# A change to a kernel

A Trainium2 kernel in Tile. Each change is traced through the code before it is run; then its result is given, and at the end why.

## The kernel

This version passes the check below. Parts that the changes do not touch are left out, as marked.

~~~python
from contextlib import ExitStack
import concourse.bass as bass
import concourse.tile as tile
from concourse import mybir
from concourse._compat import with_exitstack
F32 = mybir.dt.float32
BF = mybir.dt.bfloat16
I32 = mybir.dt.int32
AF = mybir.ActivationFunctionType
ALU = mybir.AluOpType
AX = mybir.AxisListType
PSUM = bass.MemoryType.PSUM
DRAM = bass.MemoryType.DRAM
HEADS = 8
# ... lines 15 to 20 left out
def general_path(ctx: ExitStack, tc: tile.TileContext, x, src, dst, edge_attr,
                              edge_weight, Wq, bq, Wk, bk, Wv, bv, Wo, bo, lam, out):
    nc = tc.nc
    N, F = x.shape
    E = src.shape[0]
    P = 128
    NH = -(-N // P)
    NREST = N - (NH - 1) * P
    NPART, NFIN = 14, 7
# ... lines 30 to 32 left out
    B = 4
# ... lines 34 to 40 left out
    consts = ctx.enter_context(tc.tile_pool(name="consts", bufs=1))
    dram = ctx.enter_context(tc.tile_pool(name="dram", bufs=1, space=DRAM))
    q_table = dram.tile([NH * P, F], F32, name="q_table")
# ... lines 44 to 52 left out
    nc.vector.tensor_scalar(ident_hi, ident, float(P), None, op0=ALU.mult)
# ... lines 54 to 57 left out
    slots = consts.tile([P, P], BF, name="slots")
    nc.gpsimd.iota(slots, pattern=[[1, P]], base=0, channel_multiplier=0,
                   allow_small_or_imprecise_dtypes=True)
# ... lines 61 to 72 left out
    for lo in range(0, NH, NPART):
        hi = min(lo + NPART, NH - 1)
# ... lines 75 to 87 left out
    with tc.tile_pool(name="wload", bufs=2) as wload, \
            tc.tile_pool(name="wps", bufs=2, space=PSUM) as wps:
        for w, to in ((Wq, wqv[:, 0, :]), (Wv, wqv[:, 1, :]), (Wk, wk), (Wo, wo)):
            w_in = wload.tile([P, F], F32, name="w_in")
            nc.sync.dma_start(w_in, w)
            w_ps = wps.tile([P, F], F32, name="w_ps")
            nc.tensor.transpose(w_ps, w_in, ident)
            nc.scalar.copy(to, w_ps)
    edges = tc.alloc_tile_pool(name="edges", bufs=1)
# ... lines 97 to 105 left out
    with tc.tile_pool(name="prep", bufs=1) as prep:
# ... lines 107 to 135 left out
    with tc.tile_pool(name="node", bufs=2) as node, \
            tc.tile_pool(name="node_ps", bufs=2, space=PSUM) as node_ps, \
            tc.tile_pool(name="hist", bufs=4) as hist, \
            tc.tile_pool(name="hist_ps", bufs=1, space=PSUM) as hist_ps:
        for lo in range(0, NH, NPART):
# ... lines 141 to 149 left out
            for i in range(NPART):
# ... lines 151 to 155 left out
                hT = node.tile([P, P], F32, name="hT", bufs=3)
# ... lines 157 to 176 left out
        before = hist.tile([P, 1], F32, name="before", bufs=1)
        nc.vector.tensor_copy(before, before_ps)
        nc.vector.tensor_scalar(end, upto, before, None, op0=ALU.add)
        nc.vector.tensor_sub(start, end, degree)
    def to_rows(pool, at, shape, name):
        p = shape[0]
        a = pool.tile([P] + shape[1:], I32, name=name + "_a")
        b = pool.tile([P] + shape[1:], I32, name=name + "_b")
        c = pool.tile([P] + shape[1:], I32, name=name + "_c")
        nc.vector.tensor_scalar(a[:p], at, P - 1, 4, op0=ALU.bitwise_and, op1=ALU.logical_shift_left)
        nc.vector.tensor_scalar(b[:p], at, 7, C - 1, op0=ALU.logical_shift_right, op1=ALU.bitwise_and)
        nc.vector.tensor_scalar(c[:p], at, 11, 11, op0=ALU.logical_shift_right,
                                op1=ALU.logical_shift_left)
        nc.vector.tensor_tensor(a[:p], a[:p], b[:p], op=ALU.bitwise_or)
        nc.vector.tensor_tensor(a[:p], a[:p], c[:p], op=ALU.bitwise_or)
        return a
    with tc.tile_pool(name="work", bufs=3) as work, \
            tc.tile_pool(name="tables", bufs=3) as tables, \
            tc.tile_pool(name="edge_ps", bufs=1, space=PSUM) as edge_ps:
        whole = edge_attr[:J * P, :].rearrange("(p j) f -> p j f", p=P)
        table = start
        for j, nb, p in groups:
            ea = work.tile([P, B, F], F32, name="ea", bufs=4)
# ... lines 200 to 203 left out
            qq = work.tile([P, B, 2, F], F32, name="qq", bufs=4)
# ... lines 205 to 225 left out
            at = work.tile([P, 2, B], F32, name="at")
# ... lines 227 to 230 left out
                same = work.tile([P, P], F32, name="same", bufs=2)
# ... lines 232 to 240 left out
            place = work.tile([P, B], I32, name="place")
            nc.vector.tensor_add(place[:p, :nb], at[:p, 0, :nb], at[:p, 1, :nb])
            row = to_rows(work, place[:p, :nb], [p, nb], "row")
            eT_ps = edge_ps.tile([P, B, P], F32, name="eT_ps", bufs=2)
# ... lines 245 to 248 left out
            k_ps = edge_ps.tile([P, B, F], F32, name="k_ps", bufs=2)
            nc.tensor.matmul(k_ps[:p, :nb, :], ones[:, :p], bk_row[:, :nb, :], start=True, stop=False)
            for b in range(nb):
                nc.tensor.matmul(k_ps[:p, b, :], eT[:, b, :p], wk, start=False, stop=(b == nb - 1))
            prod = work.tile([P, B, 3, F], F32, name="prod", bufs=2)
            nc.vector.tensor_mul(prod[:p, :nb, 0:2, :], qq[:p, :nb, :, :],
                                 k_ps[:p, :nb, None, :].to_broadcast([p, nb, 2, F]))
            nc.vector.tensor_mul(prod[:p, :nb, 2, :], qq[:p, :nb, 0, :], qq[:p, :nb, 1, :])
            line = work.tile([P, B, R], F32, name="line")
# ... lines 258 to 260 left out
            nc.scalar.copy(line[:p, :nb, ATT], att[:p, j:j + nb])
            nc.scalar.copy(line[:p, :nb, DST:],
                           dst_f[:p, j:j + nb, None].to_broadcast([p, nb, R - DST]))
            for b in range(nb):
                put = nc.gpsimd.indirect_dma_start(
                    out=ordered, out_offset=bass.IndirectOffsetOnAxis(ap=row[:p, b:b + 1], axis=0),
# ... lines 267 to 270 left out
    W = 512
    NB = W // P
    lists = ordered.rearrange("(g s e c) r -> s e g (c r)", g=4, s=NS, e=P)
    kept = states.rearrange("(g s e c) r -> s e g c r", g=4, s=NS, e=P)
    with tc.tile_pool(name="scan", bufs=2) as scan, \
            tc.tile_pool(name="scan_ps", bufs=2, space=PSUM) as scan_ps, \
            tc.tile_pool(name="back_ps", bufs=2, space=PSUM) as back_ps:
        last_d, last_m, last_den, last_num = None, None, None, None
        for s in range(NS):
            ls = scan.tile([P, 4, C, R], F32, name="ls", bufs=3)
            nc.sync.dma_start(ls.rearrange("p g c r -> p g (c r)"), lists[s])
            for c0 in range(0, C, NB):
# ... lines 283 to 302 left out
                else:
                    nc.scalar.copy(d[:, 0:1], last_d)
                    nc.scalar.copy(m[:, 0:1], last_m)
                nc.scalar.copy(d[:, 1:], d_ps)
# ... lines 307 to 330 left out
                for i, t in enumerate((m[:, 1:], den, num)):
# ... lines 332 to 335 left out
                    nc.scalar.copy(ts[:, :, :, i, :].rearrange("p g b r -> p b g r"), t_ps)
                nc.sync.dma_start(kept[s, :, :, c0:c0 + NB, :].rearrange("e g c r -> e g (c r)"),
                                  ts.rearrange("p g b i r -> p g (b i r)"))
    with tc.tile_pool(name="ends", bufs=1) as ends, \
            tc.tile_pool(name="fin", bufs=2) as fin, \
            tc.tile_pool(name="fin_ps", bufs=2, space=PSUM) as fin_ps:
# ... lines 342 to 344 left out
        some = ends.tile([P, NH], F32, name="some")
        nc.vector.tensor_scalar(some, degree, 0.0, None, op0=ALU.is_gt)
# ... lines 347 to 355 left out
        rows = to_rows(ends, spot, [P, 4, NH], "rows")
        for lo in range(0, NH, NFIN):
            st = fin.tile([P, NFIN, 4, 3 * R], F32, name="st", bufs=3)
            for i in range(NFIN):
                for g in range(4):
                    nc.gpsimd.indirect_dma_start(
                        out=st[:, i, g, :], out_offset=None, in_=states,
                        in_offset=bass.IndirectOffsetOnAxis(ap=rows[:, g, lo + i:lo + i + 1], axis=0))
# ... lines 364 to 399 left out
            for i in range(0, NFIN, B):
# ... lines 401 to 404 left out
                hT = fin.tile([P, B, P], F32, name="hT")
                nc.scalar.copy(hT[:, :nb], h_ps[:, :nb])
                o_ps = fin_ps.tile([P, B, F], F32, name="o_ps")
                nc.tensor.matmul(o_ps[:, :nb, :], ones, bo_row[:, :nb, :], start=True, stop=False)
                for b in range(nb):
                    nc.tensor.matmul(o_ps[:, b, :], hT[:, b, :], wo, start=False, stop=(b == nb - 1))
                o = fin.tile([P, B, F], F32, name="o")
                nc.scalar.copy(o[:, :nb], o_ps[:, :nb])
# ... lines 413 to 415 left out
            hi = min(lo + NFIN, NH - 1)
            nc.sync.dma_start(node_rows(out, lo, hi), y[:, :hi - lo, :])
# ... lines 418 to 420 left out
def ordered_path(ctx: ExitStack, tc: tile.TileContext, flag, x, src, dst, edge_attr, edge_weight,
                 Wq, bq, Wk, bk, Wv, bv, Wo, bo, lam, out):
    nc = tc.nc
    N, F = x.shape
    E = src.shape[0]
    P = 128
    NI = -(-N // P)
    NP = P * NI
    BE, JN = 512, 4
    NB = -(-E // BE)
    S = 5
    T = (NB + S - 1) // S
    G = T - 1
    RB = 4
    RW = NB // RB
    RC = RB * BE
    EL = E - (NB - 1) * BE
    assert S * G + 1 == NB and NB % RB == 0 and EL % JN == 0
    W = 42
    K3 = 3 * W
    H3 = 3 * HEADS
    R = S * H3
    HEAD = 64
    NU, CU = NI // 2, 7
# ... lines 445 to 454 left out
        of = parts_of(u)
        t = -(-(UN * (u + 1) + NEAR - START * of[0]) // RATE)
        return t + 2 if len(of) == 1 and t < T else None
    def first_use(g):
        lo, hi = g * JN * P, (g + 1) * JN * P
        return min((t for t in range(G) for s in range(S)
                    if START * s + RATE * t - NEAR < hi and START * s + RATE * t + NEAR + W > lo),
# ... lines 462 to 470 left out
    assert all((t - 2) * S + 2 > (2 * i + 2) * S for i, (t, g) in enumerate(in_loop))
    dram = ctx.enter_context(tc.tile_pool(name="dram", bufs=1, space=DRAM))
    q_table = dram.tile([NP, F], F32, name="q_table")
    q3_table = dram.tile([3 * NP, F], BF, name="q3_table")
    rel_d = dram.tile([NB, BE], BF, name="rel_d")
    FB = HEAD + BE
    far_d = dram.tile([(NB + 1) * FB], BF, name="far_d")
    sums = [dram.tile([NP, 2, 2 * H3], F32, name=f"sums{i}") for i in range(S)]
    pinned = {}
    def pin(inst):
        engine = str(inst.ins.engine)
        if engine in pinned:
            tc.add_manual_dep(inst.ins, pinned[engine], mybir.DependencyInfo(
                mybir.DependencyClass.NoSync, mybir.DependencyReason.DATA), reason="in order")
        pinned[engine] = inst.ins.name
        return inst
    consts = ctx.enter_context(tc.tile_pool(name="consts", bufs=1))
    jp = consts.tile([P, P], I32, name="jp")
    pin(nc.gpsimd.iota(jp, pattern=[[1, P]], base=0, channel_multiplier=-1))
    ident = consts.tile([P, P], F32, name="ident")
    pin(nc.vector.tensor_scalar(ident, jp, 0.0, None, op0=ALU.is_equal))
# ... lines 492 to 500 left out
    pin(nc.gpsimd.iota(threes, pattern=[[3, W]], base=0, channel_multiplier=-1,
                   allow_small_or_imprecise_dtypes=True))
    nc.vector.tensor_scalar(threes, threes, 0.0, None, op0=ALU.is_le)
    nc.vector.tensor_reduce(third, threes, AX.X, ALU.add)
    before = consts.tile([P, 1], F32, name="before")
# ... lines 506 to 519 left out
    blank = jp.bitcast(F32)[:, :2 * 2 * H3]
# ... lines 521 to 524 left out
    minus_b = consts.tile([P, P], BF, name="minus_b")
    nc.vector.tensor_scalar(minus_b, ident, -1.0, None, op0=ALU.mult)
    shows = consts.tile([K4, JN, S, W], BF, name="shows")
    ends_t = [consts.tile([K4, P], BF, name=f"ends_t{i}") for i in range(2)]
    for to in ends_t:
# ... lines 530 to 533 left out
    LOOK, QQ, RAW, SOON, DRAIN = 26, 28, 24, 3, 12
    FIRST, REST = 3, 5
    AHEAD, IDX, EDGES = LOOK + FIRST, 8, 5
    ends_ab = consts.tile([P, REST * JN, 2, 2 * H3], F32, name="ends_ab")
    spare = ends_ab.rearrange("p n i c -> p (n i c)")
    firsts = spare[:, :FIRST * JN * F].rearrange("p (g j f) -> g p j f", g=FIRST, j=JN)
    base_f = spare[0:1, :T * S].rearrange("o (t s) -> o t s", s=S)
# ... lines 541 to 543 left out
    gath = edges.enter_context(tc.tile_pool(name="gath", bufs=QQ))
    load = edges.enter_context(tc.tile_pool(name="load", bufs=2))
    sources = {}
    def load_sources(t, of=slice(0, S)):
# ... lines 548 to 559 left out
        lo = t if t < G else t - 1
        return lo, slice(0, S * G) if t < G else slice(1, S * G + 1)
    def fetch(t):
        if t >= T:
            return
        at, part = block_rows(t)
        relb = None
        if t < G:
            relb = load.tile([K3, S, BE], BF, name="relb")
            pin(nc.sync.dma_start(relb, rel_d[part].rearrange("(s b) e -> s b e", b=G)
                                  [None, :, at, :].to_broadcast([K3, S, BE])))
        if t % 2 == 0:
# ... lines 572 to 574 left out
            of = bass.AP(far_d.tensor, far_d.offset + lo, [[G * FB, S], [0, H3], [1, n * FB]])
            pin(nc.sync.dma_start(fars[t // 2][:, :n].rearrange("r b f -> r (b f)"), of))
        far = fars[t // 2][:, t % 2]
        to = [mybir.EngineType.SP] if t < G - 1 else [mybir.EngineType.SP, mybir.EngineType.Activation]
# ... lines 579 to 585 left out
    def fetch_rows(t, of=range(S)):
        if t >= G:
            return
        if 0 in of:
            st[t]["win"] = load.tile([K3, S, F], BF, name="win")
        for s in of:
            pin(nc.sync.dma_start(st[t]["win"][:, s, :],
                                  q3_table[bass.ds(base_v[t][s] * 3, K3), :]))
    def fetch_edges(g):
        if g < end and g % S in EA:
            n = EA[g % S]
            ea = load.tile([P, n, JN * F], F32, name=f"ea_{n}", bufs=1)
            for i in range(n):
                eas[g + i] = ea[:, i]
            pin(nc.sync.dma_start(
                ea, edge_attr[:end * BE, :].rearrange("(s b p j) f -> p s b (j f)", s=S, b=G, p=P)
                [:, g % S:g % S + n, g // S, :]))
    ohs = {}
    def one_hots(g):
        if g < end:
            oh = ohs[g] = load.tile([K3, BE], BF, name="oh", bufs=5)
            d = st[g // S]["relb"][:, g % S, :]
            pin(nc.scalar.activation(d, d, AF.Abs, bias=before[:K3]))
            pin(nc.scalar.activation(oh, d, AF.Relu, bias=1.0, scale=-1.0))
    raw = {k: consts.tile([P, RAW, JN], F32, name=f"raw_{k}") for k in ("inv", "shift")}
    def gather(g, held=None):
        if g < end:
            qq = qqs[g] = firsts[g] if g < FIRST else gath.tile([P, JN, F], F32, name="qq")
            for j in range(JN):
                rows = pin(nc.gpsimd.indirect_dma_start(
                    out=qq[:, j, :], out_offset=None, in_=x if g < RAW else q_table,
# ... lines 617 to 619 left out
                if held is not None:
                    tc.add_manual_dep(rows.ins, held, mybir.DependencyInfo(
# ... lines 622 to 633 left out
        at = s * G * BE
# ... lines 635 to 637 left out
        n = min(T, (E - at) // BE)
        pin(nc.sync.dma_start(tops[:, :n, s:s + 1],
                              dst[None, at + BE - 1:at + (n - 1) * BE + BE:BE, None]))
    few = {}
    def fetch_few():
        few["i"] = consts.tile([2 * EL, 1], I32, name="few_i")
# ... lines 644 to 658 stand in the diff
        to = to.rearrange("p (u k) f -> p u (k f)", k=2)
        full = min(lo + n, NU - 1) - lo
        if full < n:
            pin(nc.gpsimd.memset(to[96:, full:, :], 0.0))
            pin(q.dma_start(to[:LAST, full, :],
                            x[(NU - 1) * 2 * P:, :].rearrange("(p k) f -> p (k f)", k=2)))
        pin(q.dma_start(to[:, :full, :], units(x, lo, full, F)))
    now = {}
# ... lines 667 to 677 left out
        pin(nc.scalar.activation(of, sq, AF.Sqrt, bias=eps, scale=1.0 / F))
# ... lines 679 to 682 left out
    with tc.tile_pool(name="prep", bufs=1) as prep, \
            tc.tile_pool(name="node", bufs=2) as node, \
            tc.tile_pool(name="prep_ps", bufs=2, space=PSUM) as prep_ps, \
            tc.tile_pool(name="node_ps", bufs=3, space=PSUM) as node_ps:
# ... lines 687 to 702 left out
        def load_x(of):
            for g, n in of:
                n = len(range(g * JN, min(NI, (g + n) * JN)))
                nodes_in(xq[:, g * JN:g * JN + n, :], g * 2, n // 2, nc.sync)
        load_x(runs[:1])
        load_sources(0, slice(1, S))
        pin(nc.sync.dma_start(w_in[:, 0, :], Wq))
        load_x(runs[1:2])
        load_x(runs[2:8])
        load_sources(1)
        load_x(runs[8:])
# ... lines 714 to 736 left out
        def turn_edges(of, to, which=range(RB)):
# ... lines 738 to 747 left out
            return prep.tile([P, RC], BF, name="of", tag="of")[:RW]
        due = places.bitcast(F32)
        pin(nc.gpsimd.iota(due, pattern=[[RATE, T], [START, S]], base=0, channel_multiplier=0,
                           allow_small_or_imprecise_dtypes=True))
        def near_due():
            offset = prep.tile([1, T, S], F32, name="offset", tag="terms")
# ... lines 754 to 759 left out
        def cast_dst():
            pin(nc.scalar.copy(dst_f, dst_r))
# ... lines 762 to 782 left out
        def store_far():
            rows = far_d[:NB * FB].rearrange("(r a e) -> r a e", a=RB, e=FB)
            pin(nc.sync.dma_start(rows[:, :, HEAD:], got["cuts"].rearrange("r (a e) -> r a e", a=RB)))
            pin(nc.sync.dma_start(rows[:, :, :HEAD], got["heads"]))
# ... lines 787 to 789 left out
        def turn_w(i, to):
            w_ps = prep_ps.tile([P, F], F32, name="t_ps")
            pin(nc.tensor.transpose(w_ps, w_in[:, i, :], ident))
            pin(nc.scalar.copy(to, w_ps))
# ... lines 794 to 812 left out
        def turn_h(p):
            n = len(tiles_of(p))
            h_ps = node_ps.tile([P, JN, P], F32, name="h_ps")
            for b, i in enumerate(tiles_of(p)):
                pin(nc.tensor.transpose(h_ps[:, b, :], xq[:, i, :], ident))
            hT = hTs[p] = node.tile([P, JN, P], F32, name="hT", bufs=2)
            pin(nc.scalar.copy(hT[:, :n], h_ps[:, :n]))
        def nodes_q(p):
            n, g = len(tiles_of(p)), order[p]
            q_ps = node_ps.tile([P, JN, F], F32, name="q_ps")
# ... lines 823 to 827 left out
            pin(nc.sync.dma_start(units(q_table, g * 2, n // 2, F),
                                  q.rearrange("p (u k) f -> p u (k f)", k=2)))
            del hTs[p]
# ... lines 831 to 833 left out
        def term_1(i):
            q3s[i] = node.tile([P, JN, 3, F], BF, name="q3", bufs=2)
            pin(nc.scalar.copy(q3s[i][:, :, 0, :], q_of(i)))
        def term_2(i):
            rest = rests[i] = prep_ps.tile([P, JN, F], F32, name="t_ps")
            pin(nc.tensor.matmul(rest, ident, q_of(i), start=True, stop=False))
            pin(nc.tensor.matmul(rest, minus_b, q3s[i][:, :, 0, :], start=False, stop=True))
            pin(nc.scalar.copy(q3s[i][:, :, 1, :], rest))
        def term_3(i):
            q3 = q3s.pop(i)
            pin(nc.vector.tensor_sub(q3[:, :, 2, :], rests.pop(i), q3[:, :, 1, :]))
# ... lines 845 to 848 left out
        raw["hT"], raw["q"] = {}, {}
        def raw_measure(lo, hi, g):
            if g == lo:
                now["stats"] = node.tile([P, 4 * JN, 6], F32, name="raw_stats", bufs=1)
            for j in range(JN):
                pin(nc.vector.bn_stats(now["stats"][:, (g - lo) * JN + j, :], qqs[g][:, j, :]))
            if g == hi - 1:
                n = (hi - lo) * JN
                of, by = [raw[k][:, lo:hi, :].rearrange("p g j -> p (g j)") for k in ("inv", "shift")]
                now["sum"] = sum_up(node, now["stats"][:, :n], n, of, by)
        def raw_root():
            now["root"] = root_of(*now.pop("sum"))
        def raw_invert():
            invert(*now.pop("root"))
        def raw_turn(g):
            h_ps = node_ps.tile([P, JN, P], F32, name="h_ps")
            for j in range(JN):
                pin(nc.tensor.transpose(h_ps[:, j, :], qqs[g][:, j, :], ident))
            hT = raw["hT"][g] = node.tile([P, JN, P], F32, name="hT", bufs=2)
            pin(nc.scalar.copy(hT, h_ps))
        def raw_product(g):
            q_ps = raw["q"][g] = node_ps.tile([P, JN, F], F32, name="q_ps")
            for j in range(JN):
                pin(nc.tensor.matmul(q_ps[:, j, :], raw["hT"][g][:, j, :], wq, start=(j == 0),
                                     stop=(j == JN - 1)))
        def raw_add(g):
            pin(nc.vector.tensor_add(qqs[g], raw["q"].pop(g), bq_all[:, None, :].to_broadcast([P, JN, F])))
# ... lines 876 to 881 left out
        def beside(turn, *of):
            side.setdefault(turn, []).append(of)
# ... lines 884 to 892 left out
        for lo, turn in ((0, 7), (4, 11), (8, 15), (12, 20)):
            for g in range(lo, lo + 4):
                beside(turn + g - lo, raw_measure, lo, lo + 4, g)
            beside(turn + 4, raw_root)
            beside(turn + 5, raw_invert)
# ... lines 898 to 902 left out
        def aside(turn):
            for of in side.pop(turn, []):
# ... lines 905 to 910 left out
        def measure(n):
            for at in range(done[0], min(done[0] + n, NI)):
                lo, hi = parts[0]
                if at == lo:
                    now["tiles"] = node.tile([P, 20, 6], F32, name="stats", bufs=1)
                pin(nc.vector.bn_stats(now["tiles"][:, at - lo, :], row_of(at)))
                if at == hi - 1:
                    measured.append(sum_up(node, now["tiles"][:, :hi - lo], hi - lo, inv[:, lo:hi], shift[:, lo:hi]))
                    parts.pop(0)
                done[0] = at + 1
        def settle():
            while rooted:
                invert(*rooted.pop(0))
        def ready():
            while measured:
                rooted.append(root_of(*measured.pop(0)))
        measure(8)
        ready()
        for g in range(-2, GN):
# ... lines 930 to 940 left out
            for of in range(RAW):
                turn = (5 * of - 30) // 4
                if max(turn, -2) == g:
                    gather(of, pinned[str(mybir.EngineType.PE)] if g >= 0 else None)
            aside(g)
            if g == 9:
# ... lines 947 to 953 stand in the diff
    fin = ctx.enter_context(tc.tile_pool(name="fin", bufs=2))
    def unit_in(to, u):
        to = to.rearrange("p k f -> p (k f)")
        if u < NU - 1:
            pin(nc.sync.dma_start(to, units(x, u, 1, F)[:, 0, :]))
        else:
# ... lines 960 to 964 left out
    def scores_of(ab, score):
        den, num = ab[:, :, 0, 0:H3], ab[:, :, 0, H3:]
# ... lines 967 to 970 left out
    class Nodes:
        def __init__(self, of):
            self.of = of
            self.n = 2 * len(of)
            self.h = self.hT = None
        def load_x(self, to=None):
            self.x = fin.tile([P, JN, F], F32, name="x_in", bufs=5) if to is None else to
            for i, u in enumerate(self.of):
                unit_in(self.x[:, 2 * i:2 * i + 2, :], u)
        def load_sums(self, to=None, more=None):
            self.ab = fin.tile([P, JN, 2, 2 * H3], F32, name="ab", bufs=3) if to is None else to
# ... lines 982 to 986 left out
        def load_last(self, to, q, which):
            of = [u for u in self.of if len(parts_of(u)) > which]
            if of:
                s, i = parts_of(of[0])[which], self.of.index(of[0])
                assert all(parts_of(u)[which] == s for u in of) and of == self.of[i:i + len(of)]
# ... lines 992 to 995 left out
        def normalize(self, lo, hi):
            if lo == 0 and self.h is None:
                self.h = fin.tile([P, JN, F], F32, name="h", bufs=4)
            for b in range(lo, min(hi, self.n)):
                n = column(2 * self.of[b // 2] + b % 2)
                pin(nc.scalar.activation(self.h[:, b, :], self.x[:, b, :], AF.Relu,
                                         bias=shift[:, n:n + 1], scale=inv[:, n:n + 1]))
        def scores(self):
            n = self.n
# ... lines 1005 to 1016 stand in the diff
            if bias is not None:
                self.begin_product(to, bias)
            for b in range(self.n):
                pin(nc.tensor.matmul(to[:, b, :], self.hT[:, b, :], w, start=False,
                                     stop=(b == self.n - 1)))
        def project_v(self, to):
            self.held = to
            self.product(to, bv3, wv)
        def keep_v(self, to):
            self.product(to, bv3, wv)
            self.held = self.h[:, :self.n]
            pin(nc.scalar.copy(self.held, to[:, :self.n]))
# ... lines 1029 to 1034 left out
        def project_o(self, to, begun=False):
            n = self.n
            self.product(to, None if begun else bo3, wo)
            o = self.h[:, :n]
            self.held = to
            pin(nc.scalar.activation(o, to[:, :n], AF.Copy, scale=SLOPE))
# ... lines 1041 to 1054 left out
    pairs, todo = {}, sorted((stored_at(u), u) for u in range(NU) if stored_at(u) is not None)
    for t in range(0, T - 1, 2):
        if len(todo) > 1 and todo[1][0] <= t:
            pairs[t] = Nodes([todo.pop(0)[1], todo.pop(0)[1]])
    rest, left = [], sorted([u for _, u in todo] + [u for u in range(NU) if stored_at(u) is None])
    while left:
        n = 2 if len(left) > 1 and left[1] == left[0] + 1 else 1
        rest.append(Nodes(left[:n]))
        left = left[n:]
    rest.sort(key=lambda of: -of.n)
    with tc.tile_pool(name="work", bufs=2) as work, \
            tc.tile_pool(name="scan", bufs=2) as scan, \
            tc.tile_pool(name="ps", bufs=1, space=PSUM) as ps:
        ks, eTs, qds, q_ps, lTs = {}, {}, {}, {}, {}
        def turn(g):
            eT_ps = ps.tile([P, JN, P], F32, name="eT_ps", bufs=1)
            for j in range(JN):
                pin(nc.tensor.transpose(eT_ps[:, j, :], eas[g][:, j * F:(j + 1) * F], ident))
            eT = work.tile([P, JN, P], F32, name="eT", bufs=3)
            pin(nc.scalar.copy(eT, eT_ps))
            eTs[g] = eT
        def project(g):
            k_ps = ks[g] = ps.tile([P, JN, F], F32, name="k_ps", bufs=2)
            for j in range(JN):
                pin(nc.tensor.matmul(k_ps[:, j, :], eTs[g][:, j, :], wk, start=(j == 0), stop=False))
            pin(nc.tensor.matmul(k_ps, ones3, bk3, start=False, stop=True))
            del eTs[g]
        def spread_q(g):
            s, d = g % S, st[g // S]
            qd_ps = q_ps[g] = ps.tile([P, JN, F], F32, name="qd_ps", bufs=2)
            for j in range(JN):
                pin(nc.tensor.matmul(qd_ps[:, j, :], ohs[g][:, j * P:(j + 1) * P],
# ... lines 1087 to 1093 stand in the diff
                lTs[t] = scan.tile([P, JN, S, H3], F32, name="lT", bufs=4)
            prod = work.tile([P, JN, 3, F], F32, name="prod", bufs=1)
            pin(nc.vector.tensor_mul(prod[:, :, 0, :], qqs[g], ks[g]))
            pin(nc.vector.tensor_mul(prod[:, :, 1, :], qqs[g], q_ps[g]))
            pin(nc.vector.tensor_mul(prod[:, :, 2, :], qds[g], ks[g]))
            pin(nc.vector.tensor_reduce(lTs[t][:, :, s, :],
                                        prod.rearrange("p j i (h d) -> p j (i h) d", d=DIM), AX.X,
                                        ALU.add))
            del ks[g], q_ps[g], qds[g], qqs[g]
        last = {}
        assert len(rest) <= REST
# ... lines 1105 to 1112 left out
        def small(shape, name):
            return ps.tile(shape, F32, name=name, tag="small", bufs=3)
        l_end = scan.tile([R, HEAD], F32, name="l_end", bufs=1)
        nc.vector.memset(l_end, 0.0)
        def turn_logits(t):
            l_ps = small([R, P, JN], "l_ps")
# ... lines 1119 to 1122 left out
        def turn_head(t):
            n = HEAD // JN
            h_ps = small([R, n, JN], "h_ps")
# ... lines 1126 to 1129 left out
            if t == 0:
                l_few = scan.tile([R, HEAD], F32, name="l_few", bufs=1)
                pin(nc.scalar.copy(l_few, st[t]["l_head"]))
                pin(nc.sync.dma_start(l_end[:R - H3, :], l_few[H3:, :]))
        def logits_few():
            eT_ps = small([P, EL], "few_ps")
            pin(nc.tensor.transpose(eT_ps, few["ea"], ident[:EL, :EL]))
            eT = scan.tile([P, EL], F32, name="few_eT", bufs=1)
            pin(nc.scalar.copy(eT, eT_ps))
            k_ps = small([EL, F], "few_ps")
            pin(nc.tensor.matmul(k_ps, ones3[:, :EL], b3[:, 1, :], start=True, stop=False))
            pin(nc.tensor.matmul(k_ps, eT, wk, start=False, stop=True))
            prod = work.tile([P, JN, 3, F], F32, name="prod", bufs=1)[:EL, 0]
            for i in range(2):
                pin(nc.vector.tensor_mul(prod[:, 2 * i, :], few["q"][:, i, :], k_ps))
            pin(nc.vector.tensor_mul(prod[:, 1, :], few["q"][:, 0, :], few["q"][:, 1, :]))
            l = scan.tile([EL, H3], F32, name="few_l", bufs=1)
            pin(nc.vector.tensor_reduce(l, prod.rearrange("p i (h d) -> p (i h) d", d=DIM), AX.X,
                                        ALU.add))
            l_ps = small([H3, EL], "few_ps")
            pin(nc.tensor.transpose(l_ps, l, ident[:EL, :EL]))
            lT = scan.tile([H3, EL], F32, name="few_lT", bufs=1)
            pin(nc.scalar.copy(lT, l_ps))
            pin(nc.sync.dma_start(l_end[R - H3:, :EL], lT))
        def scan_here(t):
# ... lines 1155 to 1159 left out
            pin(nc.scalar.copy(last["u"], u[:, BE - 1:]))
# ... lines 1161 to 1165 left out
        def scan_on(t):
            d = st[t]
            n = BE if t < G else HEAD
            u = gath.tile([P, JN, F], F32, name="qq")[:R].rearrange("r j f -> r (j f)")
# ... lines 1170 to 1189 left out
        def turn_max(t):
            d = st[t]
            if t == G:
                d["mT"] = small([HEAD, R], "m_ps")
                pin(nc.tensor.transpose(d["mT"], d["m"], ident[:R, :R]))
                return
            m_ps = d["mT"] = small([P, JN, R], "m_ps")
            for j in range(JN):
                pin(nc.tensor.transpose(m_ps[:, j, :], d["m"][:, j::JN], ident[:R, :R]))
        def powers(t):
            d = st[t]
            if t < G:
                mT = d["mT"].rearrange("p j (s c) -> p j s c", s=S)
                back = work.tile([P, JN, S, 2, H3], F32, name="back")
# ... lines 1204 to 1208 left out
                del lTs[t]
            else:
                back = fin.tile([P, JN, F], F32, name="x_in", bufs=5).rearrange("p j f -> p (j f)")
                back = back[:HEAD, :S * 2 * H3].rearrange("p (s i c) -> p s i c", s=S, i=2)
# ... lines 1213 to 1215 left out
        def weigh_powers(t):
            back = st[t]["weigh"]
            if t == G:
                pin(nc.vector.tensor_mul(back[:, :, 1, :], back[:, :, 0, :],
                                         att_g[:, :, None].to_broadcast([HEAD, S, H3])))
                return
            at, part = block_rows(t)
            att = st[t].get("att", att_t[:, part, :].rearrange("p (s b) j -> p j s b", b=G)[:, :, :, at:at + 1])
            pin(nc.vector.tensor_mul(back[:, :, :, 1, :], back[:, :, :, 0, :],
                                     att.to_broadcast([P, JN, S, H3])))
# ... lines 1226 to 1232 left out
        def show_ends(t):
            sel = st[t]["sel"] = work.tile([P, JN, S, W], F32, name="sel", bufs=3)
            if t == G:
                of = sel[:HEAD, 0]
                d = small([HEAD, S, W], "d_ps")
                pin(nc.tensor.matmul(d.rearrange("p s w -> p (s w)"), ends_t[3],
                                     shows_g.rearrange("k s w -> k (s w)"), start=True, stop=True))
                pin(nc.scalar.activation(of, d, AF.Abs))
                pin(nc.scalar.activation(of, of, AF.Relu, bias=1.0, scale=-1.0))
                return
            for i in range(0, JN, 2):
                bank = small([P, JN * F], "d_ps")
                d = bank[:, :2 * S * W].rearrange("p (j s w) -> p j s w", j=2, s=S)
                pin(nc.tensor.matmul(bank[:, :2 * S * W], ends_t[t % 2 if t < G - 1 else 2],
                                     shows[:, i:i + 2].rearrange("k j s w -> k (j s w)"),
                                     start=True, stop=True))
                if i and t < G - 3:
                    at, part = block_rows(t)
                    att = bank[:, 2 * S * W:2 * S * W + JN * S].rearrange("p (j s) -> p j s", j=JN)
                    st[t]["att"] = att[:, :, :, None]
                    pin(nc.tensor.matmul(att, ident, att_t[:, part, :].rearrange("p (s b) j -> p j s b", b=G)
                                         [:, :, :, at], start=True, stop=True))
                pin(nc.scalar.activation(sel[:, i:i + 2], d, AF.Abs))
            pin(nc.scalar.activation(sel, sel, AF.Relu, bias=1.0, scale=-1.0))
        def to_rows(t, copy=nc.scalar.copy):
            d = st[t]
            n, js = (P, JN) if t < G else (HEAD, 1)
            rows = work.tile([P, S, 2 * H3], F32, name="rows", bufs=3)
            if t < G - 2:
                w_ps = small([3 * W, S, 2 * H3], "w_ps")
                for lo, hi in ((0, 3), (3, S)):
                    for j in range(JN):
                        pin(nc.tensor.matmul(w_ps[:(hi - lo) * W, lo:hi].rearrange("p s c -> p (s c)"),
                                             d["sel"][:n, j, lo:hi, :].rearrange("p s w -> p (s w)"),
                                             d["back"][j][:n, lo:hi].rearrange("p s i c -> p (s i c)"),
                                             start=(j == 0), stop=(j == JN - 1)))
                for lo, hi in ((0, 3), (3, S)):
# ... lines 1270 to 1276 stand in the diff
                                         d["back"][j][:n, s].rearrange("p i c -> p (i c)"),
                                         start=(s == 0 and j == 0), stop=(s == S - 1 and j == js - 1)))
            pin(copy(rows[:W, :S], w_ps))
            d["rows"] = [rows[:W, s, :] for s in range(S)]
        def put_rows(t, of=range(S), q=nc.sync):
            for s in of:
                first = 1 if t == 0 and s > 0 else 0
                upto = 1 if t == T - 1 and s < S - 1 else W
                pin(q.dma_start(
                    sums[s][first:NP][bass.ds(base_v[t][s], upto - first), t % 2, :],
                    st[t]["rows"][s][first:upto, :]))
            if S - 1 in of:
                del st[t], base_v[t]
        def later(f, t, *more):
            if 0 <= t < T:
                f(t, *more)
        def nodes_before(t, s):
# ... lines 1294 to 1316 stand in the diff
                new.turn(small([P, JN, P], "node_ps"))
            if new and not even and s == 4:
                new.weigh(new.held)
            if old and even and s == (1 if t < T else 2):
                old.turn(small([P, JN, P], "node_ps"))
            if old and even and s == 4:
# ... lines 1323 to 1326 left out
        assert len(rest) <= len(starts)
        late, turned = {}, {2: (0, 1), 5: (2, 3), 7: (4,)}
        def halves(n=2):
            return [gath.tile([P, JN, F], F32, name="qq") for _ in range(n)]
        def begin_rest(at):
            if at in turned:
                late.update(zip(turned[at], halves(len(turned[at]))))
            for r, (of, begin) in enumerate(zip(rest, starts)):
                if at == begin:
                    to, of.h = halves()
                    of.load_x(to)
                if at == begin + 2:
                    of.normalize(0, 4)
                if at == begin + 3:
                    of.hT = late[r]
                    of.turn(small([P, JN, P], "node_ps"))
                if at == begin + 4:
                    of.keep_v(small([P, JN, F], "node_ps"))
            if at == 6:
                for of in rest:
                    of.more = None
                    two = [i for i, u in enumerate(of.of) if len(parts_of(u)) > 1]
                    if two:
                        of.both = slice(2 * two[0], 2 * two[-1] + 2)
                        more = gath.tile([P, JN, F], F32, name="qq").rearrange("p j f -> p (j f)")
                        of.more = more[:, :of.n * 4 * H3].rearrange(
# ... lines 1353 to 1355 left out
        def load_q(g):
            n = min(JN, NI - g * JN)
            of = parts_q[g] = work.tile([P, JN, F], F32, name="q_in", bufs=1)[:, :n]
            pin(nc.sync.dma_start(of.rearrange("p (u k) f -> p u (k f)", k=2),
                                  units(q_table, g * 2, n // 2, F)))
        def first_term(g):
            of = parts_q[g]
            n = of.shape[1]
            q3 = work.tile([P, JN, 3, F], BF, name="q3", bufs=1)[:, :n]
            pin(nc.scalar.copy(q3[:, :, 0, :], of))
            parts_q[g] = of, q3
        def other_terms(g):
            of, q3 = parts_q[g]
            n = of.shape[1]
            rest = small([P, JN, F], "rest_ps")[:, :n]
            parts_q[g] = of, q3, rest
            pin(nc.tensor.matmul(rest, ident, of, start=True, stop=False))
            pin(nc.tensor.matmul(rest, minus_b, q3[:, :, 0, :], start=False, stop=True))
            pin(nc.scalar.copy(q3[:, :, 1, :], rest))
        def third_term(g):
            of, q3, rest = parts_q[g]
            pin(nc.vector.tensor_sub(q3[:, :, 2, :], rest, q3[:, :, 1, :]))
        def put_terms(g):
            of, q3, rest = parts_q.pop(g)
# ... lines 1380 to 1384 left out
        def terms_between(t, s):
# ... lines 1386 to 1391 left out
            elif t % 2 == 1 and s == 1:
                first_term(g)
            elif t % 2 == 1 and s == 2:
                other_terms(g)
            elif t % 2 == 1 and s == 3:
                third_term(g)
            elif t % 2 == 1 and s == 4:
                put_terms(g)
        raw_hT, raw_q = {}, {}
        def raw_last(g):
# ... lines 1402 to 1404 left out
            if k == 0:
                now["stats"] = scan.tile([P, 4 * JN, 6], F32, name="raw_stats", bufs=1)
            if k < 4:
                for j in range(JN):
                    pin(nc.vector.bn_stats(now["stats"][:, k * JN + j, :], qqs[lo + k][:, j, :]))
            elif k == 4:
                of, by = [raw[i][:, lo:lo + 4, :].rearrange("p g j -> p (g j)") for i in ("inv", "shift")]
                now["root"] = root_of(*sum_up(scan, now["stats"], 4 * JN, of, by, bufs=1))
            else:
                invert(*now.pop("root"))
        def raw_turn(g):
            if SOON <= g < RAW:
                h_ps = small([P, JN, P], "node_ps")
                for j in range(JN):
                    pin(nc.tensor.transpose(h_ps[:, j, :], qqs[g][:, j, :], ident))
                raw_hT[g] = fin.tile([P, JN, P], F32, name="hT")
                pin(nc.scalar.copy(raw_hT[g], h_ps))
        def raw_product(g):
            if SOON <= g < RAW:
                q_ps = raw_q[g] = small([P, JN, F], "node_ps")
# ... lines 1425 to 1427 left out
                del raw_hT[g]
        def raw_add(g):
            if SOON <= g < RAW:
                pin(nc.vector.tensor_add(qqs[g], raw_q.pop(g),
# ... lines 1432 to 1441 left out
        def sorted_in():
            bad_ps = small([1, P], "bad_ps")
# ... lines 1444 to 1457 left out
        tests = [
# ... lines 1459 to 1470 left out
        turn(0)
        project(0)
        spread_q(0)
        turn(1)
        raw_rectify(SOON)
        for g in range(end):
# ... lines 1477 to 1479 left out
            if g >= FIRST:
# ... lines 1481 to 1483 left out
            if g + 2 < end:
                turn(g + 2)
# ... lines 1486 to 1491 left out
            logits(g)
            if s == 0:
                later(turn_head, t - 1)
                later(scan_here, t - 2)
                if t > 1:
                    scan_head(t - 1)
# ... lines 1498 to 1506 stand in the diff
                later(powers, t - 2)
                fetch(t + 2)
                if t == G - 1:
                    turn_logits(t - 1)
                    scan_on(t - 1)
            elif s == 3:
                later(show_ends, t - 2)
                if t < G - 1:
                    later(weigh_powers, t - 2)
            elif t < G - 1:
                later(to_rows, t - 2)
# ... lines 1518 to 1527 stand in the diff
                later(put_rows, t - 3, [0, 1] if s == 0 else [s + 1])
            if t == G - 1:
                if s < 3:
                    select(G - 2 + s)
                if s == 2:
                    show_ends(G - 2)
                elif s == 4:
                    show_ends(G - 1)
# ... lines 1536 to 1541 left out
                raw_rectify(g + SOON + 1)
            if g < end - 1:
                nodes_between(t, s)
            terms_between(t, s)
            if 0 < g <= S + 1:
                load_bounds(g - 1)
            if s == 4 and 10 <= t < 10 + JN:
# ... lines 1549 to 1556 stand in the diff
                pin(nc.scalar.dma_start(
                    sums[g][of[0] * UN:(of[0] + len(of)) * UN].rearrange(
# ... lines 1559 to 1578 stand in the diff
        last_pair.weigh(last_pair.held)
        to_rows(G - 2)
        put_rows(G - 2)
        to_rows(G)
        put_rows(G, q=nc.scalar)
        to_rows(G - 1, nc.vector.tensor_copy)
        put_rows(G - 1, range(3))
        put_rows(G - 1, range(3, S), nc.scalar)
# ... lines 1587 to 1593 stand in the diff
        leaving.store(nc.scalar)
        last_pair.add_x(nc.vector)
        last_pair.store(nc.scalar)
# ... lines 1597 to 1602 stand in the diff
        score = scan.tile([P, len(rest) * JN, HEADS], F32, name="end_score", bufs=1)
        def join(r, engine):
            ab, more = ends_ab[:, r * JN:r * JN + rest[r].n], rest[r].more
            halves_of(ab, engine)
            if more is not None:
                to = ab[:, rest[r].both, 0, :]
                pin(engine.tensor_add(to, to, more[:, rest[r].both, 0, :]))
        def begin_end(r):
            of = rest[r]
            if r < 2:
                join(r, nc.vector)
            of.score = score[:, r * JN:(r + 1) * JN]
            scores_of(ends_ab[:, r * JN:r * JN + of.n], of.score[:, :of.n])
            of.weigh(of.held)
            of.turn(small([P, JN, P], "node_ps"))
        def leave(r, q=nc.sync):
            rest[r].add_x(nc.gpsimd if r < 2 else nc.vector)
            rest[r].store(q)
# ... lines 1621 to 1631 stand in the diff
        rest[-1].project_o(places_o[-1], begun=True)
        leave(len(rest) - 2, nc.scalar)
        leave(len(rest) - 1)
@with_exitstack
def kernel_body(ctx: ExitStack, tc: tile.TileContext, x, src, dst, edge_attr,
                              edge_weight, Wq, bq, Wk, bk, Wv, bv, Wo, bo, lam, out):
# ... lines 1638 to 1668 left out
~~~

## The check

Each version is built for the chip and then run in the instruction-level simulator with its race detector on. The run must end, and the outputs must be finite and agree with the reference within bounds. A version can fail by a data race, a semaphore race, a deadlock, NaN or inf, wrong values, a read of memory that it has not written, or a refusal by the build. The simulator fills memory that was never written with NaN and refuses most reads of bytes that still belong to an earlier tile. Tile gives a tile its slot at its first write; tiles of one tag take their slots in the order in which the code first writes them, while other ready work may be reordered; a deadlock over slots is found when the kernel is built. The race detector takes semaphore waits and drains, with what follows from them, as order. Queue order serves between TensorE's matmuls and transposes, except in the row-tile case below; on another engine it does not order a compute instruction's write after an earlier compute instruction's read, whatever the distance. It also counts as data races, when nothing orders them, two engines on one PSUM bank and 32-partition quadrant, reads included; two matmuls from different row tiles of one tiling mode into one bank and quadrant; and two Pool instructions in which different Q7 cores both read or both write the same 16 partitions, the cores being counted from each operand's start partition. A wait on an engine's compute instruction covers its earlier compute instructions. Most reads of SBUF or PSUM bytes last written under another tensor's name are refused, padding included.

## Change 1, to the kernel above

~~~diff
--- before.py
+++ after.py
@@ -644,15 +644,14 @@
         for i, t in enumerate((src, dst)):
             pin(nc.sync.dma_start(few["i"][i * EL:(i + 1) * EL, :], t[end * BE:, None]))
     def gather_few():
-        rows = gath.tile([P, JN, F], F32, name="qq")[:2 * EL]
-        few["q"], few["ea"] = rows[:EL, 0:2, :], rows[:EL, 2, :]
+        tiles = spare[:2 * EL, FIRST * JN * F:FIRST * JN * F + 3 * F].rearrange("p (i f) -> p i f", i=3)
+        few["all"], few["q"], few["ea"] = tiles, tiles[:EL, 0:2, :], tiles[:EL, 2, :]
         pin(nc.sync.dma_start(few["ea"], edge_attr[end * BE:, :]))
         pin(nc.gpsimd.indirect_dma_start(
-            out=rows[:, 0, :], out_offset=None, in_=q_table,
+            out=tiles[:, 0, :], out_offset=None, in_=q_table,
             in_offset=bass.IndirectOffsetOnAxis(ap=few["i"], axis=0)))
-        return rows
-    def part_few(rows):
-        pin(nc.sync.dma_start(rows[:EL, 1, :], rows[EL:, 0, :]))
+    def part_few():
+        pin(nc.sync.dma_start(few["q"][:, 1, :], few["all"][EL:, 0, :]))
     def units(t, lo, n, c):
         return t[lo * 2 * P:(lo + n) * 2 * P, :].rearrange("(u p k) c -> p u (k c)", p=P, k=2)
     def nodes_in(to, lo, n, q):
@@ -947,7 +946,7 @@
                 fetch_few()
         for g in range(RAW, AHEAD):
             gather(g)
-        rows_few = gather_few()
+        gather_few()
         for turn in range(GN, GN + 2):
             aside(turn)
         assert not side
@@ -1005,12 +1004,12 @@
             score = self.score = fin.tile([P, JN, HEADS], F32, name="score")
             halves_of(self.ab[:, :n], nc.vector)
             scores_of(self.ab[:, :n], score[:, :n])
-        def turn(self, to):
+        def turn(self, to, copy=nc.scalar.copy):
             for b in range(self.n):
                 pin(nc.tensor.transpose(to[:, b, :], self.h[:, b, :], ident))
             if self.hT is None:
                 self.hT = fin.tile([P, JN, P], F32, name="hT")
-            pin(nc.scalar.copy(self.hT[:, :self.n], to[:, :self.n]))
+            pin(copy(self.hT[:, :self.n], to[:, :self.n]))
         def begin_product(self, to, bias):
             pin(nc.tensor.matmul(to[:, :self.n, :], ones3, bias[:, :self.n, :], start=True, stop=False))
         def product(self, to, bias, w):
@@ -1087,7 +1086,7 @@
                                      d["win"][:, s, :], start=(j == 0), stop=(j == JN - 1)))
             qds[g] = work.tile([P, JN, F], F32, name="qd")
             pin(nc.scalar.copy(qds[g], qd_ps))
-            del ohs[g]
+            now["oh"] = ohs.pop(g)
         def logits(g):
             s, t = g % S, g // S
             if s == 0:
@@ -1270,7 +1269,8 @@
                     pin(nc.scalar.copy(rows[:(hi - lo) * W, lo:hi], w_ps[:(hi - lo) * W, lo:hi]))
                 d["rows"] = [rows[s % 3 * W:(s % 3 + 1) * W, s, :] for s in range(S)]
                 return
-            w_ps = small([W, S, 2 * H3], "w_ps")
+            w_ps = ps.tile([P, JN, F], F32, name="qd_ps" if t == G else "k_ps", bufs=2)
+            w_ps = w_ps.rearrange("p j f -> p (j f)")[:W, :S * 2 * H3].rearrange("p (s c) -> p s c", s=S)
             for s in range(S):
                 for j in range(js):
                     pin(nc.tensor.matmul(w_ps[:, s, :], d["sel"][:n, j, s, :],
@@ -1294,23 +1294,29 @@
             new, old = pairs.get(t - t % 2), pairs.get(t - t % 2 - 2)
             if new and t % 2 == 1 and s == 4:
                 new.project_v(small([P, JN, F], "node_ps"))
-            if t == G - 1 and s == 4:
-                new.keep_v(small([P, JN, F], "node_ps"))
             if old and t % 2 == 0 and s == 4:
                 old.project_o(small([P, JN, F], "node_ps"))
         def nodes_between(t, s):
             new, old = pairs.get(t - t % 2), pairs.get(t - t % 2 - 2)
             even = t % 2 == 0
+            if t == G - 2 and s == 3:
+                pairs[G - 1].load_x()
             if new and even and s == 0:
-                new.load_x()
+                if t < G - 1:
+                    new.load_x()
+                else:
+                    new.normalize(0, 4)
             if new and even and s == 2:
-                new.normalize(0, 2 if t < G - 1 else 4)
+                if t < G - 1:
+                    new.normalize(0, 2)
+                else:
+                    new.turn(small([P, JN, P], "node_ps"))
             if new and even and s == 3:
                 new.load_sums()
                 if t < G - 1:
                     new.normalize(2, 4)
                 else:
-                    new.turn(small([P, JN, P], "node_ps"))
+                    new.keep_v(small([P, JN, F], "node_ps"))
             if new and not even and s == 0:
                 new.scores()
             if new and not even and s == 1:
@@ -1498,9 +1504,9 @@
                 later(select, t - 2)
             elif s == 1:
                 later(scan_back, t - 2)
-                if t == 3:
-                    part_few(rows_few)
-                elif t == 4:
+                if t == 12:
+                    part_few()
+                elif t == 24:
                     logits_few()
             elif s == 2:
                 later(turn_max, t - 2)
@@ -1518,10 +1524,8 @@
                 later(turn_logits, t - 1)
             else:
                 turn_logits(G - 1)
-                pairs[G - 1].keep_v(small([P, JN, F], "node_ps"))
                 weigh_powers(G - 3)
                 scan_on(G - 1)
-                to_rows(G - 3)
             ahead, k = (t + 2, s - 3) if s > 2 else (t + 1, s + 2)
             fetch_rows(ahead, [k])
             if s < S - 1:
@@ -1549,8 +1553,8 @@
                 load_att(t - 10)
             if g == 7:
                 show()
-            elif 0 <= g - 21 < len(tests):
-                tests[g - 21]()
+            elif 0 <= g - 131 < len(tests):
+                tests[g - 131]()
             begin_rest(g - (end - DRAIN))
             if g < S:
                 of = [u for u in range(NU) if g in parts_of(u)]
@@ -1559,20 +1563,28 @@
                         "(n p) i c -> p n (i c)", p=P),
                     blank[:, None, :].to_broadcast([P, 2 * len(of), 2 * 2 * H3])))
         leaving, last_pair = pairs[G - 3], pairs[G - 1]
+        unused = ps.tile([P, JN, F], F32, name="eT_ps", bufs=1)
+        def keep_on(n):
+            for _ in range(n):
+                pin(nc.tensor.matmul(unused.rearrange("p j f -> p (j f)"), minus_b[:K3, :], now["oh"],
+                                     start=True, stop=True))
+        show_ends(G)
+        to_rows(G - 3)
         put_rows(G - 3)
         scan_head(G - 1, st[G - 1]["l"][:, :HEAD])
         scan_back(G - 2)
+        keep_on(2)
         turn_max(G - 2)
-        show_ends(G)
         scan_on(G)
         scan_back(G - 1)
         powers(G - 2)
         scan_back(G)
+        keep_on(2)
         turn_max(G - 1)
         turn_max(G)
-        weigh_powers(G - 2)
         powers(G)
         powers(G - 1)
+        weigh_powers(G - 2)
         weigh_powers(G)
         weigh_powers(G - 1)
         last_pair.scores()
@@ -1587,7 +1599,7 @@
         for of in rest:
             if of.more is not None:
                 halves_of(of.more[:, of.both], nc.gpsimd)
-        last_pair.turn(small([P, JN, P], "node_ps"))
+        last_pair.turn(small([P, JN, P], "node_ps"), nc.vector.tensor_copy)
         leaving.project_o(small([P, JN, F], "node_ps"))
         last_pair.project_o(small([P, JN, F], "node_ps"))
         leaving.add_x(nc.vector)
@@ -1597,6 +1609,7 @@
         places_o = [ps.tile([P, JN, F], F32, name="eT_ps", bufs=1)]
         for r in range(2):
             places_o += [ps.tile([P, JN, F], F32, name=name, bufs=2) for name in ("k_ps", "qd_ps")]
+        keep_on(8)
         for r, of in enumerate(rest):
             of.load_last(ends_ab[:, r * JN:r * JN + of.n], nc.sync, 0)
             of.begin_product(places_o[r], bo3)
@@ -1621,11 +1634,12 @@
         for r in range(2, len(rest)):
             join(r, nc.gpsimd)
         begin_end(0)
-        for r in range(1, len(rest) - 1):
+        rest[0].project_o(places_o[0], begun=True)
+        begin_end(1)
+        for r in range(2, len(rest) - 1):
             begin_end(r)
             rest[r - 1].project_o(places_o[r - 1], begun=True)
-            if r > 1:
-                leave(r - 2)
+            leave(r - 2)
         rest[-2].project_o(places_o[-2], begun=True)
         begin_end(len(rest) - 1)
         leave(len(rest) - 3)
~~~

### Trace

1. The diff, hunk by hunk.
   - `gather_few`/`part_few`: three F-wide rows move from a `qq` slot of `gath` to the tail of `spare` (tile `ends_ab`), and the call site changes with them.
   - `Nodes.turn`: gains a `copy` argument.
   - `spread_q`: `now["oh"] = ohs.pop(g)`.
   - `to_rows`, t >= G-2: `w_ps` moves from tag `small` to `k_ps` or `qd_ps`.
   - `nodes_before`/`nodes_between`: pair G-1 loads x at t=G-2, s=3, then normalizes at s=0, turns at s=2 and runs `keep_v` at s=3 of t=G-1.
   - `part_few` moves to t=12 and `logits_few` to t=24.
   - Last trip: `keep_v` and `to_rows(G-3)` are removed.
   - `tests` move from g=21 to g=131.
   - Tail: `keep_on` writes `unused` (tag `eT_ps`); `show_ends(G)` and `to_rows(G-3)` come first; `weigh_powers(G-2)` is later; `last_pair.turn` copies on VectorE; the final loop is peeled.

2. Does the tail of `spare` fit? `ends_ab` holds REST*JN*2*2*H3 = 5*4*2*48 = 1920 floats per partition. The `firsts` take 3*4*128 = 1536. The new slice is [1536:1920], which ends exactly at 1920. `base_f` is at the front, on partition 0. Lines 541 to 543 are left out, so another user of the tail cannot be excluded.

3. Who writes `few` before it is read? The DMA fills `few["ea"]` on :EL, and the gather fills `tiles[:, 0, :]` on all 2*EL partitions. `part_few` writes `few["q"][:, 1, :]` from `few["all"][EL:, 0, :]`. `logits_few` reads q rows 0 and 1 and ea on :EL, so every byte is written under `ends_ab`. The partitions start at 0 for the transpose and the products. Tile tracks all accesses, the two DMAs included.

4. Is `few` overwritten before t=24, s=1, which is g=121? The printed late writes of `ends_ab` all come after the loop, beginning with the `load_last` calls. Any in lines 1353 to 1355 belong to `begin_rest` at 6, that is g = end-6. NB = 5G+1 divisible by 4 gives G = 3 mod 4. If t=24 is an ordinary block then G >= 27, end >= 135 and end-6 >= 129, which is after 121. The value of G itself is not printed.

5. Is `l_end` complete in time? It is zeroed, gets the shifted head from `turn_head(0)`, and gets `[R - H3:, :EL]` from `logits_few`. It stands for the block at G, whose scan is `scan_on(G)` after the loop. Moving one write to t=24 keeps it before that. `gath` now has one tile fewer in flight.

6. Do the tests still run? They need 131 + len(tests) <= end. The list is in left-out lines; with G=31, end=155 and there is room for 24. With G=27 some would be dropped. N and E are not printed, so this stays an open dependence. Their inputs, such as bounds and `tops`, are not in the part of the code that the diff touches.

7. `keep_on`: lhsT is `minus_b[:K3, :]`, [126, 128] BF, and rhs is `now["oh"]`, [126, 512] BF. The output is 128 x 512 fp32, one bank. `now["oh"]` is the last one-hot, and `one_hots` creates none at g >= end, so its slot is not taken. Both operands are written. Nothing reads `unused`.

8. Could `eT_ps`, bufs=1, deadlock? The first write of `unused` waits for `turn(end-1)`'s copy. `places_o[0]` is named before `keep_on(8)`, but its first write is `begin_product` after it, and a slot is given at first write. The accesses of `unused` are then all issued before that write. Both are TensorE and start at row 0; the K=126 and K=3 matmuls are not different row tiles of one mode.

9. `sel`, bufs=3: `show_ends` runs for G-2 (s=2), G-3 (s=3) and G-1 (s=4), then `show_ends(G)` now stands before `to_rows(G-3)`. Is a fourth `sel` a cycle? The ScalarE activation for G waits for a slot. The slot of G-3 is released by `to_rows(G-3)`'s matmuls on TensorE. Those follow only the G `d_ps` matmul on that engine, and need `sel` and `back` of G-3, made earlier, plus a `small` slot for `w_ps`. `d_ps` holds one of three; the banks of `show_ends(G-1)` are freed by earlier ScalarE reads. The matmuls can run, `sel` is freed, and ScalarE goes on to the `rows` copies. There is no cycle, only a wait.

10. `back`, bufs=2: G-3 is released by `to_rows(G-3)`, before `powers(G-2)`. Then G-2 and G-1 hold two, and G uses `x_in`. Delaying `weigh_powers(G-2)` only reorders vector work, before `to_rows(G-2)` in any case. `mT` has at most two `small` slots at once (G-1 and G).

11. `w_ps` in `k_ps`/`qd_ps`: S*2*H3 = 240 of 512 floats, partitions :42. All 240 columns are written, with `start` on the first matmul only, and only those are read. G-2 and G-1 take `k_ps`, G takes `qd_ps`; the last `ks` and `q_ps` are done in `logits(end-1)`. `places_o` takes two of each after the copies. PSUM: 1+2+2+3 = 8 banks.

12. Pair G-1: x at t=G-2 s=3 comes before normalize(0, 4) at s=0, which creates `h`; `turn` at s=2 makes `hT`; `keep_v` at s=3 reads `hT` and then overwrites `h`, whose transposes precede. Both old `keep_v` calls are gone, and s=3 passes `g < end - 1`. `x_in` live: leaving, last, then `back` of G, within five. The later `last_pair.weigh(last_pair.held)` finds `held` set. VectorE may read PSUM and write `hT` in SBUF, which the Trainium skill's PSUM page allows.

13. Peeled loop, REST up to 5: begin 0, project 0, begin 1; r=2 begins 2, projects 1, leaves 0; r=3 begins 3, projects 2, leaves 1; then project 3, begin 4, leave 2, project 4, leave 3 and 4. Each runs once and in order.

14. No printed line leads to a fault. The riskiest new access is the fourth `sel` of `show_ends(G)`, closed because `to_rows(G-3)`'s matmuls do not depend on the waiting ScalarE instruction. The remaining doubt lies in the hidden users of `spare`'s tail and in the tests' new place. The forecast is a pass.

Verdict before the run: it passes the check (chance of passing: 80 in 100).

### Result

The version passed the check.

## Why change 1 passed

A near version deadlocked:

~~~text
DeadlockException: Deadlock detected!
Tile sel_26485 (needed by I-26488, InstActivation from kernel.py::1239) is waiting for a slot of tag 'sel' (without tag= or offset=, a tile's tag is its name) of pool 'work' (bufs=3); all of that tag's slots are held by sel_26394, sel_26429, sel_26466.
Tile m_ps_26522 (needed by I-26523, InstMatmult from kernel.py::1193) is waiting for a slot of tag 'small' of pool 'ps' (bufs=3); all of that tag's slots are held by d_ps_26486, m_ps_26517, w_ps_26498.
[cut]
~~~

From that version to this one (the hunks that bear on the fault; 3 others are left out):

~~~diff
--- before.py
+++ after.py
@@ -1254,13 +1254,11 @@
                 pin(nc.scalar.activation(sel[:, i:i + 2], d, AF.Abs))
             pin(nc.scalar.activation(sel, sel, AF.Relu, bias=1.0, scale=-1.0))
-        def to_rows(t, copy=nc.scalar.copy, of=((0, 3), (3, S))):
+        def to_rows(t, copy=nc.scalar.copy):
             d = st[t]
             n, js = (P, JN) if t < G else (HEAD, 1)
+            rows = work.tile([P, S, 2 * H3], F32, name="rows", bufs=3)
             if t < G - 2:
-                if of[0][0] == 0:
-                    d["place"] = work.tile([P, S, 2 * H3], F32, name="rows", bufs=3), \
-                        small([3 * W, S, 2 * H3], "w_ps")
-                rows, w_ps = d["place"]
-                for lo, hi in of:
+                w_ps = small([3 * W, S, 2 * H3], "w_ps")
+                for lo, hi in ((0, 3), (3, S)):
                     for j in range(JN):
                         pin(nc.tensor.matmul(w_ps[:(hi - lo) * W, lo:hi].rearrange("p s c -> p (s c)"),
@@ -1268,9 +1266,8 @@
                                              d["back"][j][:n, lo:hi].rearrange("p s i c -> p (s i c)"),
                                              start=(j == 0), stop=(j == JN - 1)))
-                for lo, hi in of:
+                for lo, hi in ((0, 3), (3, S)):
                     pin(nc.scalar.copy(rows[:(hi - lo) * W, lo:hi], w_ps[:(hi - lo) * W, lo:hi]))
                 d["rows"] = [rows[s % 3 * W:(s % 3 + 1) * W, s, :] for s in range(S)]
                 return
-            rows = work.tile([P, S, 2 * H3], F32, name="rows", bufs=3)
             w_ps = ps.tile([P, JN, F], F32, name="qd_ps" if t == G else "k_ps", bufs=2)
             w_ps = w_ps.rearrange("p j f -> p (j f)")[:W, :S * 2 * H3].rearrange("p (s c) -> p s c", s=S)
@@ -1566,10 +1569,11 @@
                 pin(nc.tensor.matmul(unused.rearrange("p j f -> p (j f)"), minus_b[:K3, :], now["oh"],
                                      start=True, stop=True))
+        show_ends(G)
+        to_rows(G - 3)
+        put_rows(G - 3)
         scan_head(G - 1, st[G - 1]["l"][:, :HEAD])
-        last_pair.keep_v(ps.tile([P, JN, F], F32, name="qd_ps", bufs=2))
-        show_ends(G)
         scan_back(G - 2)
+        keep_on(2)
         turn_max(G - 2)
-        to_rows(G - 3, of=((0, 3),))
         scan_on(G)
         scan_back(G - 1)
@@ -1581,6 +1585,4 @@
         powers(G)
         powers(G - 1)
-        to_rows(G - 3, of=((3, S),))
-        put_rows(G - 3)
         weigh_powers(G - 2)
         weigh_powers(G)
~~~

The easiest place to break is `show_ends(G)`. Its `sel` is the fourth of a tag with `bufs=3`, and the slot it needs is that of G-3, freed only when all of `to_rows(G-3)`'s matmuls are done. Here `to_rows(G-3)` stands directly behind it and is whole. On TensorE only the `d_ps` matmul comes between, and `w_ps` can take another `small` slot, so the matmuls run while ScalarE waits.

The near version split that call. `of=((0, 3),)` came after `turn_max(G - 2)`, and `of=((3, S),)` only after `powers(G - 1)`, behind `turn_max(G)` in the pinned TensorE order. Its message shows the cycle. `sel_26485` waits for a held `sel` slot. `m_ps_26522`, likely that of `turn_max(G)`, waits for `small`, held by `d_ps_26486` (its reader waits for `sel`), `w_ps_26498` (half written) and `m_ps_26517` (by its number that of `turn_max(G - 1)`; its reader is in `powers(G - 1)`, in lines not printed, so what holds that reader back is not shown). The second half of `to_rows(G-3)` could never be reached.

The deciding rule comes from the code's pins and the message: what frees a slot must not be pinned behind an instruction that waits for it, directly or through another tag.

On a chip. No chip run of this version is shown, and a pass in the simulator leaves that open.

The trace in hindsight. Step 9 decided it: it found the fourth `sel` and showed that `to_rows(G-3)`'s matmuls do not need the blocked ScalarE instruction. Steps 10 and 11 correctly counted `back`, `mT` and the 8 PSUM banks. Steps 2 and 6 rested on left-out lines: other users of the tail of `spare`, and the length of `tests` with the value of G. The pass settles the first as far as the simulator sees it. It also shows that every test ran at `g - 131`, since the last of them writes `flag`, which the kernel reads afterwards: without it that would be a read of memory that the kernel has not written.

To carry over. When a late call takes one more tile than its tag has slots, check that the instructions freeing the slot it will get stand, on their pinned engine, before any that needs a slot held up by the waiting one, across all tags involved.
